# A change to a kernel

A Trainium2 kernel in raw Bass. Each change is traced through the code before it is run; then its result is given, and at the end why.

## The inputs

The reference program's inputs, by name, type and shape:

~~~text
L0_attn_x: float32 [16, 256, 128]
L0_attn_Wq: float32 [128, 128]
L0_attn_Wk: float32 [128, 128]
L0_attn_Wv: float32 [128, 128]
L0_attn_Wp: float32 [128, 128]
L0_attn_bp: float32 [128]
L0_attn_conv_w: float32 [128, 3]
L0_attn_conv_b: float32 [128]
L0_ffn_router_w: float32 [128, 8]
L0_ffn_router_b: float32 [8]
L0_ffn_gate_w: float32 [8, 128, 344]
L0_ffn_up_w: float32 [8, 128, 344]
L0_ffn_down_w: float32 [8, 344, 128]
L0_ffn_sh_gate_w: float32 [128, 344]
L0_ffn_sh_up_w: float32 [128, 344]
L0_ffn_sh_down_w: float32 [344, 128]
~~~

## The kernel

This version passes the check below. Parts that the changes do not touch are left out, as marked.

~~~python
from contextlib import ExitStack
import numpy as np
import concourse.bass as bass
from concourse import mybir
F32 = mybir.dt.float32
F32R = mybir.dt.float32r
I32 = mybir.dt.int32
ALU = mybir.AluOpType
# ... lines 9 to 14 stand in the diff
        self.n, self.k, self.r, self.least = n, k, r, least
    def past(self, depth):
        if isinstance(self.n, int):
            return self.n >= depth
        assert self.least >= depth
        return True
def pipeline(eng, total, lag, ring, step, between=None, loop=True, peeled=1):
    def at(s, r, k, least):
        def turn(d):
            if isinstance(s, int):
                n = s - d
                return Turn(n, n % ring, n // ring, n) if 0 <= n < total else None
            return Turn(s - d, (k - d) % ring, r + (k - d) // ring, least - d)
        return turn
    for s in range(peeled * ring if loop else total):
        step(at(s, 0, s % ring, s))
        if between and s == 0:
            between()
    if loop:
        with eng.Fori(peeled, total // ring) as r:
            for k in range(ring):
                step(at(r * ring + k, r, k, peeled * ring + k))
    for s in range(total, total + lag):
        step(at(s, 0, s % ring, s))
class Chain:
    def __init__(self, eng, sem, start=0):
        self.eng, self.sem, self.n = eng, sem, start
    def link(self, ins):
        self.n = self.n + 1
        ins.then_inc(self.sem, 1)
        self.eng.wait_ge(self.sem, self.n)
def build(nc, x, wqT, wkvT, wpT, bp, conv_w, conv_b, router_w, router_b,
          gate_w, up_w, down_w, sh_gate_w, sh_up_w, sh_down_w, out, slots, pair_out):
    B, S, D = x.shape
    NT = B * S // P
    G = 4
    NG = NT // G
    GT = G * P
    BG = GT // S
    TB = S // P
    HEADS = 16
    HD = D // HEADS
    E, _, F = gate_w.shape
    FC = [P, P, F - 2 * P]
# ... lines 59 to 64 stand in the diff
    EPS = 1e-5
    assert D == P and len(FC) == 3 and 0 < FC[2] <= P and TILES % 8 == 0
    with ExitStack() as ctx:
        def sb(name, shape, dt=F32):
            return ctx.enter_context(nc.sbuf_tensor(name, shape, dt))
        def sem(name):
            return ctx.enter_context(nc.semaphore(name))
        acc = sb("acc", [P, NT, D])
        rec = sb("rec", [P, NT, REC])
        xT = sb("xT", [P, NT * P])
        W = sb("W", [P, E + 1, WCOLS], F32R)
        stage = sb("stage", [P, 2, GU + NC * P])
        split = sb("split", [P, 8192], F32R)
        work = sb("work", [P, 8392])
        ident = sb("ident", [P, P])
        head_rows = sb("head_rows", [P, HEADS])
        head_block = sb("head_block", [P, HEADS, HD])
        before = sb("before", [P, P])
# ... lines 83 to 86 left out
        router_sb = sb("router_sb", [P, E])
        rbias = sb("rbias", [P, E])
        bpb = sb("bpb", [P, D])
        cw = sb("cw", [P, 3])
        cb = sb("cb", [P, 1])
        pad = sb("pad", [P, REC])
# ... lines 93 to 98 stand in the diff
        tile_no = sb("tile_no", [P, TILES])
        mv = sb("mv", [P, NT, 2])
        small = sb("small", [P, 14, NT])
        cols = sb("cols", [P, 6, E])
# ... lines 103 to 109 stand in the diff
                n = int(np.prod(shape))
                v = base[:, at[0]:at[0] + n]
                at[0] += n
# ... lines 113 to 118 left out
        qT = take(2, GT)
# ... lines 120 to 129 left out
        L = take(NT, E)
        ex = take(NT, E)
        first = take(NT, E)
        second = take(NT, E)
        chosen = take(NT, E)
        L2 = take(NT, E)
        tmp = take(NT, E)
        upto = take(E, NT)
# ... lines 138 to 144 stand in the diff
        y_s = take(G, D)
        take = area(work)
        FP = NC * P
# ... lines 148 to 150 left out
        y_buf = take(4, D)
        xs = stage[:, :, :].rearrange("p a b -> p (a b)")[:, 0:8 * REC].rearrange("p (t w) -> p t w", w=REC)
        take = area(split)
        xh_s = take(2, GT)
        xl_s = take(2, GT)
# ... lines 156 to 158 left out
        xh_e = take(2, D)
# ... lines 160 to 165 left out
        def w_down(e):
            return W[:, e, 2 * GU:WCOLS].rearrange("p (c w) -> p c w", c=NC)
        PS = ctx.enter_context(nc.psum_tensor("PS", [P, 8, 512], F32))
        kv_psum = PS[:, 1:3, :].rearrange("p b (t w) -> p (b t) w", w=2 * D)
        consts_in = sem("consts_in")
        x_in = [sem(f"x_in{j}") for j in range(NG)]
        pool_const = sem("pool_const")
        masks_ready = sem("masks_ready")
        pad_ready = sem("pad_ready")
        slots_cleared = sem("slots_cleared")
# ... lines 176 to 181 stand in the diff
        xn_ready = sem("xn_ready")
# ... lines 183 to 192 stand in the diff
        counts_mm = sem("counts_mm")
        routed = sem("routed")
        tiles_ready = sem("tiles_ready")
        spread = sem("spread")
# ... lines 197 to 217 left out
        sh_xh = sem("sh_xh")
        sh_xl = sem("sh_xl")
        sh_gu_mm = sem("sh_gu_mm")
# ... lines 221 to 224 left out
        sh_y_mm = sem("sh_y_mm")
        sh_y_act = sem("sh_y_act")
        sh_step = sem("sh_step")
        sh_added = sem("sh_added")
        h_clear = sem("h_clear")
        xs_in = [sem(f"xs_in{j}") for j in range(2)]
        ex_xT_mm = sem("ex_xT_mm")
        ex_xh = sem("ex_xh")
        ex_xl = sem("ex_xl")
        ex_gu_mm = sem("ex_gu_mm")
# ... lines 235 to 241 left out
        meta_step = sem("meta_step")
        meta_ready = sem("meta_ready")
        ex_y = sem("ex_y")
        sends = sem("sends")
        sp_loads = sem("sp_loads")
        act_holds = sem("act_holds")
        y_sent = [sem(f"y_sent{j}") for j in range(4)]
        pair_in = [sem(f"pair_in{j}") for j in range(4)]
        fin_step = sem("fin_step")
        fin_ready = sem("fin_ready")
# ... lines 252 to 256 left out
        N_CONST = 8
        @block.sync
        def _(sp):
            for g in range(NG):
                sp.dma_start(acc[:, G * g:G * g + G, :], x_rows[:, G * g:G * g + G, :]).then_inc(x_in[g], 16)
            def load_weights(gate, up, down, k):
                sp.dma_start(stage[:, k, 0:F], gate).then_inc(stage_in[k], 16)
                sp.dma_start(stage[:, k, F:GU], up).then_inc(stage_in[k], 16)
                d = stage[:, k, GU:].rearrange("p (c w) -> p c w", c=NC)
                sp.dma_start(d[:, 0:2, :], down[0:2 * P, :].rearrange("(c p) w -> p c w", p=P)).then_inc(stage_in[k], 16)
                sp.dma_start(d[0:FC[2], 2, :], down[2 * P:F, :]).then_inc(stage_in[k], 16)
            sp.wait_ge(stage_clear, 1)
            load_weights(sh_gate_w, sh_up_w, sh_down_w, 0)
            load_weights(gate_w[0], up_w[0], down_w[0], 1)
            sp.wait_ge(pad_ready, 1)
            sp.dma_start(slot_rows, pad[:, :].unsqueeze(1).to_broadcast([P, TILES, REC])).then_inc(slots_cleared, 16)
            for e in range(1, E):
                sp.wait_ge(w_split, e)
                load_weights(gate_w[e], up_w[e], down_w[e], (e + 1) % 2)
            sp.wait_ge(w_split, E + 1)
            sp.wait_ge(spread, 16 * 2 * NT)
            def xs_load(turn):
                t = turn(0)
                if t.past(2):
                    sp.wait_ge(ex_xT_mm, 4 * t.n - 4)
                    sp.sem_inc(sp_loads, 1)
                    sp.wait_ge(meta_ready, t.n - 1)
                    sp.sem_inc(sp_loads, 1)
                sp.dma_start(xs[:, 4 * t.k:4 * t.k + 4, :],
                             slot_rows[:, bass.ds(t.n * 4, 4), :]).then_inc(xs_in[t.k], 16)
            pipeline(sp, TILES // 4, 0, 2, xs_load)
            for j in range(4):
                sp.wait_ge(y_sent[j], 16 * TILES // 4)
            pair = pair_out.rearrange("(t p) d -> p t d", p=P)
            Q = NT // 4
# ... lines 292 to 298 stand in the diff
                sp.dma_start(out_rows[:, j * Q:(j + 1) * Q, :], acc[:, j * Q:(j + 1) * Q, :]).then_inc(stored, 16)
            sp.wait_ge(stored, 64)
        @block.gpsimd
        def _(pool):
            c = Chain(pool, pool_const)
            pool.memset(stage[:, :, GU + 2 * P:], 0.0).then_inc(stage_clear, 1)
# ... lines 305 to 314 stand in the diff
                                      base=0, pattern=[[-HD, HEADS]], channel_multiplier=1))
            c.link(pool.affine_select(out=head_rows[:, :], in_=head_rows[:, :], compare_op=ALU.is_ge, fill=0.0,
                                      base=HD - 1, pattern=[[HD, HEADS]], channel_multiplier=-1))
            pool.tensor_copy(head_block[:, :, :], head_rows[:, :].unsqueeze(2).to_broadcast([P, HEADS, HD]))
            c.link(pool.memset(before[:, :], 1.0))
            c.link(pool.affine_select(out=before[:, :], in_=before[:, :], compare_op=ALU.is_gt, fill=0.0,
                                      base=0, pattern=[[1, P]], channel_multiplier=-1))
            c.link(pool.memset(same_expert[:, :, :], 1.0))
# ... lines 323 to 359 stand in the diff
            pe.wait_ge(consts_in, 16 * N_CONST)
            def norm_step(turn):
                if t := turn(0):
                    pe.wait_ge(xn_ready, t.n + 1)
# ... lines 364 to 384 stand in the diff
                nc.tensor.matmul(PS[:, 6, 0:NT * E], before[:, :], m, start=True, stop=True)
                nc.tensor.matmul(PS[:, 6, NT * E:2 * NT * E], ones[:, :], m, start=True, stop=True).then_inc(counts_mm, 1)
            def attention_step(turn):
# ... lines 388 to 426 left out
                if t := turn(2):
                    pe.wait_ge(at_ready, t.n + 1)
                    if t.past(1):
                        pe.wait_ge(proj_added, t.n)
                    for j in range(G):
                        m = nc.tensor.matmul(PS[:, 7, j * D:(j + 1) * D], atT[:, t.k, j * P:(j + 1) * P], wp_sb[:, :],
# ... lines 433 to 439 stand in the diff
                nc.tensor.matmul(out_ap, lh, rl, start=False, stop=False)
                return nc.tensor.matmul(out_ap, ll, rh, start=False, stop=True)
            def shared_step(turn):
                gu, y = turn(1), turn(2)
                for c in range(NC):
                    if gu:
                        par = (gu.k + c) % 2
                        if c == 0:
                            pe.wait_ge(sh_xl, gu.n + 1)
                        if gu.past(1) or c >= 2:
                            pe.wait_ge(sh_h, gu.n * NC + c - 1)
                        for which in range(2):
                            a = which * F + c * P
                            m = products(PS[0:FC[c], 2 * which + par, :],
# ... lines 454 to 463 stand in the diff
                        m.then_inc(sh_y_mm, 1)
            def down(out_ap, wd, hidden):
                for c in range(NC):
                    nc.tensor.matmul(out_ap, hidden(c, 0), wd[0:FC[c], c, :], start=(c == 0), stop=False)
                    m = nc.tensor.matmul(out_ap[:, 0:D], hidden(c, 1), wd[0:FC[c], c, 0:P],
                                         start=False, stop=(c == NC - 1))
# ... lines 470 to 475 stand in the diff
                    tile_expert[0:1, bass.ds(first, 4)], engines=(mybir.EngineType.PE,), min_val=0, max_val=E - 1,
                    skip_runtime_bounds_check_because="a count of seven comparisons")[1])
            known = {}
            def expert_step(turn):
                if t := turn(1):
                    if t.k == 7:
# ... lines 482 to 487 stand in the diff
                        pe.wait_ge(ex_h, t.n - 1)
                    p = t.k % 2
                    g, u = PS[:, p, 0:F], PS[:, 2 + p, 0:F]
                    nc.tensor.matmul(g, xh_e[:, p, :], w[:, 0:F], start=True, stop=False)
                    nc.tensor.matmul(g, xh_e[:, p, :], w[:, GU:GU + F], start=False, stop=False)
                    nc.tensor.matmul(u, xh_e[:, p, :], w[:, F:GU], start=True, stop=False)
# ... lines 494 to 505 stand in the diff
                        pe.wait_ge(ex_hl, t.n - 1)
                    p = t.k % 2
                    for c in range(NC):
                        m = nc.tensor.transpose(PS[:, 4 + p, c * P:(c + 1) * P], h_e[:, p, c * P:(c + 1) * P], ident[:, :])
                    m.then_inc(ex_hT_mm, 1)
                if t := turn(3):
                    wd = W[:, bass.ds(known[t.k], 1), 2 * GU:WCOLS].rearrange("p e (c w) -> p (e c) w", c=NC)
                    pe.wait_ge(ex_hl, t.n + 1)
                    if t.past(1):
                        pe.wait_ge(ex_y, t.n)
# ... lines 516 to 520 left out
        def _(act):
            for dst, src in ((wq_sb, wqT), (wkv_sb, wkvT), (wp_sb, wpT), (cw, conv_w), (router_sb, router_w)):
                act.dma_start(dst[:, :], src).then_inc(consts_in, 16)
# ... lines 524 to 543 stand in the diff
                    if t.past(2):
                        act.wait_ge(num_mm, t.n - 1)
                    nc.scalar.activation(qT[:, t.k, :], PS[:, 0, :], ACT.Relu, scale=-1.0).then_inc(act_step, 1)
                    act.wait_ge(act_step, 2 * t.n + 1)
                    nc.scalar.activation(qT[:, t.k, :], qT[:, t.k, :], ACT.Exp, scale=-1.0).then_inc(q_act, 1)
# ... lines 549 to 553 left out
                    nc.scalar.copy(vb[:, t.k * G:(t.k + 1) * G, 0:D], kv_psum[:, :, D:2 * D]).then_inc(v_act, 1)
                    act.wait_ge(act_step, 2 * t.n + 2)
                    nc.scalar.activation(kk, kk, ACT.Exp, scale=-1.0).then_inc(k_act, 1)
                if t := turn(0):
                    act.dma_start(xr[:, t.k, :], xT[:, bass.ds(t.n * GT, GT)]).then_inc(xr_in[t.k], 16)
                if t := turn(1):
                    if t.past(2):
                        act.wait_ge(at_ready, t.n - 1)
                        act.sem_inc(act_holds, 1)
                    nc.scalar.activation(loc[:, t.k, :], xT[:, bass.ds(t.n * GT, GT)], ACT.Identity,
                                         bias=cb[:, 0:1], scale=cw[:, 1:2]).then_inc(loc_act, 1)
# ... lines 565 to 578 stand in the diff
                        act.wait_ge(sh_gu_mm, m + 1)
# ... lines 580 to 612 stand in the diff
                    if t.past(2):
                        act.wait_ge(ex_y_mm, t.n - 1)
                    nc.scalar.copy(hh_e[:, p, :], PS[:, 4 + p, 0:FP]).then_inc(ex_hh, 1)
                if t := turn(3):
                    p = t.k % 2
                    act.wait_ge(ex_y_mm, t.n + 1)
                    act.wait_ge(meta_ready, 2 * t.r + t.k // 4 + 1)
                    if t.past(2):
                        act.wait_ge(ex_y, t.n - 1)
                    nc.scalar.activation(y_half[:, p, :], PS[:, 7, P:2 * P], ACT.Copy,
                                         scale=wslot[:, t.k:t.k + 1]).then_inc(ex_y_act, 1)
            pipeline(act, TILES, 3, 8, expert_step)
        @block.vector
        def _(dve):
# ... lines 627 to 636 left out
            veps, std, r, t1, t2, rstd = (small[:, i, :] for i in range(6))
            c.link(V.tensor_scalar(veps, mv[:, :, 1], EPS, None, ALU.add))
            assert c.n == NORM_VAR
            dve.wait_ge(std_ready, 1)
            c.link(V.reciprocal(r, std))
            c.link(V.tensor_tensor(t1, r, r, ALU.mult))
# ... lines 643 to 660 stand in the diff
            c.link(V.tensor_tensor(L, PS[:, 4, 0:NT * E].rearrange("p (t e) -> p t e", e=E), by_expert(rbias[:, :]), ALU.add))
            c.link(V.tensor_reduce(m1, L, AX.X, ALU.max))
# ... lines 663 to 684 stand in the diff
            c.link(V.tensor_tensor(w2, p2, t2, ALU.mult))
            c.link(V.tensor_tensor(t1, i1, i2, ALU.is_lt))
# ... lines 687 to 696 stand in the diff
            c.link(V.tensor_tensor_scan(upto.rearrange(flat), same_expert[:, :, :].rearrange(flat),
                                        totals.rearrange(flat), 0.0, ALU.mult, ALU.add))
            n_tiles, ends, base = cols[:, 0, :], cols[:, 1, :], cols[:, 2, :]
# ... lines 700 to 708 left out
            c.link(V.tensor_tensor(pos, PS[:, 6, 0:NT * E].rearrange("p (t e) -> p t e", e=E),
                                   upto.rearrange("p e t -> p t e"), ALU.add))
            c.link(V.tensor_tensor(pos, pos, chosen, ALU.mult))
# ... lines 712 to 727 stand in the diff
            def attention_step(turn):
                if t := turn(1):
# ... lines 730 to 732 left out
                    V.scalar_tensor_tensor(l3[:, :, 1:S], x3[:, :, 0:S - 1], cw[:, 0:1], l3[:, :, 1:S],
                                           ALU.mult, ALU.add).then_inc(conv_step, 1)
                    dve.wait_ge(conv_step, t.n + 1)
                    V.scalar_tensor_tensor(l3[:, :, 0:S - 1], x3[:, :, 1:S], cw[:, 2:3], l3[:, :, 0:S - 1],
                                           ALU.mult, ALU.add).then_inc(loc_ready, 1)
                if t := turn(0):
                    dve.wait_ge(q_act, t.n + 1)
                    V.scalar_tensor_tensor(qT[:, t.k, :], PS[:, 0, :], 0.0, qT[:, t.k, :],
                                           ALU.max, ALU.add).then_inc(q_ready, 1)
                if t := turn(1):
# ... lines 743 to 749 left out
                    V.tensor_tensor(km[:, :, D:D + HEADS], st[:, :, D:D + 1].to_broadcast([P, BG, HEADS]),
                                    head_rows[:, :].unsqueeze(1).to_broadcast([P, BG, HEADS]), ALU.mult).then_inc(kvm_ready, 1)
                if t := turn(2):
# ... lines 753 to 756 left out
                    V.tensor_tensor(atT[:, t.k, :], PS[:, 6, :], loc[:, t.k, :], ALU.add).then_inc(at_ready, 1)
                if t := turn(0):
                    dve.wait_ge(k_act, t.n + 1)
                    kk = kb[:, t.k * G:(t.k + 1) * G, :]
                    V.scalar_tensor_tensor(kk, kv_psum[:, :, 0:D], 0.0, kk, ALU.max, ALU.add).then_inc(k_ready, 1)
                if t := turn(1):
# ... lines 763 to 767 left out
                    V.reciprocal(rden, den).then_inc(num_step, 1)
# ... lines 769 to 777 left out
                if t := turn(2):
                    dve.wait_ge(proj_mm, t.n + 1)
# ... lines 780 to 791 stand in the diff
                        dve.wait_ge(sh_silu, m + 1)
# ... lines 793 to 832 stand in the diff
                    p = t.k % 2
                    V.tensor_tensor(xl_e[:, p, :], PS[:, 6, 0:P], xh_e[:, p, :].bitcast(F32),
                                    ALU.subtract).then_inc(ex_xl, 1)
                if t := turn(1):
# ... lines 837 to 840 left out
                    V.tensor_tensor(h_e[:, p, 0:F], PS[:, 2 + p, 0:F], silu_e[:, p, :], ALU.mult).then_inc(ex_h, 1)
                if t := turn(2):
                    p = t.k % 2
                    dve.wait_ge(ex_hh, t.n + 1)
                    V.tensor_tensor(hl_e[:, p, :], PS[:, 4 + p, 0:FP], hh_e[:, p, :].bitcast(F32),
# ... lines 846 to 853 stand in the diff
                    V.scalar_tensor_tensor(y_buf[:, t.k % 4, :], PS[:, 7, 0:P],
                                           wslot[:, t.k:t.k + 1], y_half[:, p, :], ALU.mult, ALU.add).then_inc(ex_y, 1)
            pipeline(dve, TILES, 3, 8, expert_step)
            Q = NT // 4
            for j in range(4):
                dve.wait_ge(pair_in[j], 32)
                a = acc[:, j * Q:(j + 1) * Q, :]
# ... lines 861 to 867 stand in the diff
def kernel(**inputs):
    import concourse.bacc as bacc
# ... lines 870 to 872 left out
    def dram(name, a):
        a = np.ascontiguousarray(a)
        arrays[name] = a
        return nc.dram_tensor(name, a.shape, mybir.dt.from_np(a.dtype), kind="ExternalInput").ap()
# ... lines 877 to 884 left out
    slots = nc.dram_tensor("slots", (n_slots, d + 4), F32, kind="Internal").ap()
    pair_out = nc.dram_tensor("pair_out", (2 * tokens + n_slots, d), F32, kind="Internal").ap()
# ... lines 887 to 889 left out
~~~

## The check

Each version is built for the chip and then run in the instruction-level simulator with its race detector on. The run must end, and the outputs must be finite and agree with the reference within bounds. A version can fail by a data race, a semaphore race, a deadlock, NaN or inf, wrong values, a read of memory that it has not written, or a refusal by the build. The simulator fills memory that was never written with NaN and refuses most reads of bytes that still belong to an earlier tile.

## Change 1, to the kernel above

~~~diff
--- before.py
+++ after.py
@@ -9,6 +9,7 @@
 ACT = mybir.ActivationFunctionType
 AX = mybir.AxisListType
 P = 128
+BY_ACT = [0, 1, 4, 5]
 NORM_VAR = 3
 class Turn:
     def __init__(self, n, k, r, least):
@@ -59,6 +60,7 @@
     NC = len(FC)
     TILES = NT * 2 + E
     REC = D + 4
+    LOW, ROW, HIGH = slice(0, 2 + D), slice(2, 2 + D), slice(2, REC)
     GU = 2 * F
     WCOLS = 2 * GU + NC * 2 * P
     TOK = NT * P
@@ -93,6 +95,8 @@
         slot_id = sb("slot_id", [P, TILES])
         same_expert = sb("same_expert", [P, E, NT])
         expert_id = sb("expert_id", [P, E])
+        expert_id_up = sb("expert_id_up", [P, E])
+        tile_ends = sb("tile_ends", [P, 2, TILES])
         tile_expert = sb("tile_expert", [P, TILES], I32)
         slot_lo = sb("slot_lo", [P, NT], I32)
         slot_hi = sb("slot_hi", [P, NT], I32)
@@ -103,7 +107,7 @@
         counts_i = sb("counts_i", [P, 2, E], I32)
         dest = sb("dest", [P, 8], I32)
         wslot = sb("wslot", [P, 8])
-        meta = sb("meta", [P, 6, 4])
+        meta = sb("meta", [P, 2, 4])
         def area(base):
             at = [0]
             def take(*shape):
@@ -138,7 +142,6 @@
         pos = first
         totals = second.rearrange("p t e -> p (t e)").rearrange("p (e t) -> p e t", e=E)
         stats = work[:, routing_at:routing_at + NT * 6].rearrange("p (t s) -> p t s", s=6)
-        lgT = qT[0:E, :, :]
         take = area(work)
         silu_s = take(2, GT)
         h_s = take(2, GT)
@@ -176,6 +179,7 @@
         stage_in = [sem(f"stage_in{j}") for j in range(2)]
         stage_clear = sem("stage_clear")
         w_high = sem("w_high")
+        w_high_act = sem("w_high_act")
         w_split = sem("w_split")
         ln_step = sem("ln_step")
         std_ready = sem("std_ready")
@@ -183,10 +187,9 @@
         bias_added = sem("bias_added")
         xT_mm = sem("xT_mm")
         xT_out = sem("xT_out")
-        lg_mm = sem("lg_mm")
-        lg_out = sem("lg_out")
         logits_mm = sem("logits_mm")
         rt_step = sem("rt_step")
+        tile_step = sem("tile_step")
         shifted = sem("shifted")
         exp_ready = sem("exp_ready")
         chosen_ready = sem("chosen_ready")
@@ -292,7 +295,7 @@
             for j in range(4):
                 sp.dma_start(xT[:, j * Q * P:(j + 1) * Q * P].rearrange("p (t d) -> p t d", d=D),
                              pair[:, j * Q:(j + 1) * Q, :]).then_inc(pair_in[j], 16)
-                sp.dma_start(rec[:, j * Q:(j + 1) * Q, 0:D],
+                sp.dma_start(rec[:, j * Q:(j + 1) * Q, ROW],
                              pair[:, NT + j * Q:NT + (j + 1) * Q, :]).then_inc(pair_in[j], 16)
             for j in range(4):
                 sp.wait_ge(fin_ready, j + 1)
@@ -305,10 +308,11 @@
             c.link(pool.memset(ident[:, :], 0.0))
             c.link(pool.affine_select(out=ident[:, :], in_=ident[:, :], compare_op=ALU.not_equal, fill=1.0,
                                       base=0, pattern=[[-1, P]], channel_multiplier=1))
-            c.link(pool.memset(pad[:, 0:D], 0.0))
-            c.link(pool.memset(pad[:, D:D + 1], float(2 * TOK)))
-            c.link(pool.memset(pad[:, D + 1:D + 2], -1.0))
-            pool.memset(pad[:, D + 2:REC], 0.0).then_inc(pad_ready, 1)
+            c.link(pool.memset(pad[:, ROW], 0.0))
+            for i in (0, REC - 2):
+                c.link(pool.memset(pad[:, i:i + 1], float(TOK)))
+                c.link(pool.memset(pad[:, i + 1:i + 2], 0.0))
+            pool.sem_inc(pad_ready, 1)
             pool.memset(ones[:, :], 1.0)
             c.link(pool.memset(head_rows[:, :], 1.0))
             c.link(pool.affine_select(out=head_rows[:, :], in_=head_rows[:, :], compare_op=ALU.is_ge, fill=0.0,
@@ -323,37 +327,60 @@
             pool.memset(same_expert[:, :, 0:1], 0.0)
             exact = {"allow_small_or_imprecise_dtypes": True}
             pool.iota(expert_id[:, :], [[1, E]], base=0, channel_multiplier=0, **exact)
+            pool.iota(expert_id_up[:, :], [[1, E]], base=E, channel_multiplier=0, **exact)
             pool.iota(tile_no[:, :], [[1, TILES]], base=0, channel_multiplier=0, **exact)
             pool.iota(slot_id[:, :], [[P, TILES]], base=0, channel_multiplier=1, **exact)
             pool.memset(vb[:, :, D:D + 1], 1.0)
-            pool.iota(rec[:, :, D], [[P, NT]], base=0, channel_multiplier=1, **exact).then_inc(masks_ready, 1)
+            pool.iota(rec[:, :, 0], [[P, NT]], base=-TOK, channel_multiplier=1, **exact)
+            pool.iota(rec[:, :, REC - 2], [[P, NT]], base=0, channel_multiplier=1, **exact).then_inc(masks_ready, 1)
+            by_pool = 0
             for n in range(E + 1):
+                if n == 4:
+                    pool.wait_ge(consts_in, 16 * N_CONST)
+                    pool.wait_ge(xn_ready, NG)
+                    pool.tensor_tensor(acc[:, :, :], acc[:, :, :], bpb[:, :].unsqueeze(1).to_broadcast([P, NT, D]),
+                                       ALU.add).then_inc(bias_added, 1)
                 k, e = n % 2, (n - 1) % (E + 1)
                 pool.wait_ge(stage_in[k], 64 * (n // 2 + 1))
                 d, d_in = w_down(e), stage[:, k, GU:].rearrange("p (c w) -> p c w", c=NC)
-                pool.tensor_copy(W[:, e, 0:GU], stage[:, k, 0:GU])
-                pool.tensor_copy(d[:, :, 0:P], d_in).then_inc(w_high, 1)
-                pool.wait_ge(w_high, n + 1)
+                if n in BY_ACT:
+                    pool.wait_ge(w_high_act, BY_ACT.index(n) + 1)
+                else:
+                    pool.tensor_copy(W[:, e, 0:GU], stage[:, k, 0:GU])
+                    pool.tensor_copy(d[:, :, 0:P], d_in).then_inc(w_high, 1)
+                    by_pool += 1
+                    pool.wait_ge(w_high, by_pool)
                 pool.tensor_tensor(W[:, e, GU:2 * GU], stage[:, k, 0:GU], W[:, e, 0:GU].bitcast(F32), ALU.subtract)
                 pool.tensor_tensor(d[:, :, P:2 * P], d_in, d[:, :, 0:P].bitcast(F32), ALU.subtract).then_inc(w_split, 1)
-            pool.wait_ge(consts_in, 16 * N_CONST)
-            pool.wait_ge(xn_ready, NG)
-            pool.tensor_tensor(acc[:, :, :], acc[:, :, :], bpb[:, :].unsqueeze(1).to_broadcast([P, NT, D]),
-                               ALU.add).then_inc(bias_added, 1)
             pool.wait_ge(routed, 1)
             pool.wait_ge(slots_cleared, 16)
             for t in range(NT):
-                for at in (slot_lo, slot_hi):
-                    pool.indirect_dma_start(out=slots, out_offset=bass.IndirectOffsetOnAxis(ap=at[:, t:t + 1], axis=0),
-                                            in_=rec[:, t, :], in_offset=None).then_inc(spread, 16)
+                for at, part in ((slot_lo, LOW), (slot_hi, HIGH)):
+                    pool.indirect_dma_start(out=slots.rearrange("n (a b) -> (n a) b", b=2), out_offset=bass.IndirectOffsetOnAxis(ap=at[:, t:t + 1], axis=0),
+                                            in_=rec[:, t, part], in_offset=None).then_inc(spread, 16)
             def send(turn):
-                t = turn(0)
-                pool.wait_ge(ex_y, t.n + 1)
-                pool.sem_inc(sends, 1)
-                pool.indirect_dma_start(out=pair_out,
-                                        out_offset=bass.IndirectOffsetOnAxis(ap=dest[:, t.k:t.k + 1], axis=0),
-                                        in_=y_buf[:, t.k % 4, :], in_offset=None).then_inc(y_sent[t.k % 4], 16)
-            pipeline(pool, TILES, 0, 8, send)
+                if t := turn(0):
+                    pool.wait_ge(xs_in[t.k], 16 * (t.r + 1))
+                    c = Chain(pool, meta_step, t.n * 4)
+                    four = slice(4 * t.k, 4 * t.k + 4)
+                    m4 = xs[:, four, :]
+                    pool.tensor_tensor(wslot[:, four], m4[:, :, 1], m4[:, :, REC - 1], ALU.add)
+                    c.link(pool.tensor_tensor(place, m4[:, :, 0], m4[:, :, REC - 2], ALU.add))
+                    c.link(pool.tensor_single_scalar(none, place, float(2 * TOK), ALU.is_ge))
+                    c.link(pool.tensor_tensor(none, none, slot_id[:, bass.ds(t.n * 4, 4)], ALU.mult))
+                    c.link(pool.tensor_tensor(place, place, none, ALU.add))
+                    pool.tensor_copy(dest[:, four], place).then_inc(meta_ready, 1)
+                if t := turn(1):
+                    pool.wait_ge(meta_ready, t.n + 1)
+                    for j in range(4):
+                        pool.wait_ge(ex_y, 4 * t.n + j + 1)
+                        pool.sem_inc(sends, 1)
+                        k = 4 * t.k + j
+                        pool.indirect_dma_start(out=pair_out,
+                                                out_offset=bass.IndirectOffsetOnAxis(ap=dest[:, k:k + 1], axis=0),
+                                                in_=y_buf[:, j, :], in_offset=None).then_inc(y_sent[j], 16)
+            place, none = meta[:, 0, :], meta[:, 1, :]
+            pipeline(pool, TILES // 4, 1, 2, send)
         @block.tensor
         def _(pe):
             pe.wait_ge(masks_ready, 1)
@@ -364,21 +391,15 @@
                     if t.past(2):
                         pe.wait_ge(xT_out, t.n - 1)
                     for j in range(G):
-                        m = nc.tensor.transpose(PS[:, t.k, j * P:(j + 1) * P], rec[:, t.n * G + j, 0:D], ident[:, :])
+                        m = nc.tensor.transpose(PS[:, t.k, j * P:(j + 1) * P], rec[:, t.n * G + j, ROW], ident[:, :])
                     m.then_inc(xT_mm, 1)
                 if t := turn(1):
                     pe.wait_ge(xT_out, t.n + 1)
-                    if t.past(2):
-                        pe.wait_ge(lg_out, t.n - 1)
-                    nc.tensor.matmul(PS[0:E, 2 + t.k, :], router_sb[:, :], xT[:, bass.ds(t.n * GT, GT)],
-                                     start=True, stop=True).then_inc(lg_mm, 1)
-                if t := turn(2):
-                    pe.wait_ge(lg_out, t.n + 1)
-                    for j in range(G):
-                        m = nc.tensor.matmul(PS[:, 4, bass.ds((t.n * G + j) * E, E)], lgT[:, t.k, j * P:(j + 1) * P],
-                                             ident[0:E, 0:E], start=True, stop=True)
+                    for j in range(t.n * G, t.n * G + G):
+                        m = nc.tensor.matmul(PS[:, 4, j * E:(j + 1) * E], xT[:, j * P:(j + 1) * P], router_sb[:, :],
+                                             start=True, stop=True)
                     m.then_inc(logits_mm, 1)
-            pipeline(pe, NG, 2, 2, norm_step, loop=False)
+            pipeline(pe, NG, 1, 2, norm_step, loop=False)
             def count_tokens():
                 pe.wait_ge(chosen_ready, 1)
                 m = chosen.rearrange("p t e -> p (t e)")
@@ -433,7 +454,7 @@
                                              start=True, stop=True)
                     m.then_inc(proj_mm, 1)
             pipeline(pe, NG, 2, 2, attention_step, between=count_tokens, peeled=2)
-            pe.wait_ge(w_split, E + 1)
+            pe.wait_ge(w_split, 1)
             def products(out_ap, left, right):
                 (lh, ll), (rh, rl) = left, right
                 nc.tensor.matmul(out_ap, lh, rh, start=True, stop=False)
@@ -454,10 +475,10 @@
                                          (W[:, E, a:a + FC[c]], W[:, E, GU + a:GU + a + FC[c]]),
                                          (xh_s[:, gu.k, :], xl_s[:, gu.k, :]))
                         m.then_inc(sh_gu_mm, 1)
-                    if c == 1 and y:
+                    if c == NC - 1 and y:
                         pe.wait_ge(sh_hl, y.n * NC + NC)
-                        if y.past(1):
-                            pe.wait_ge(sh_added, y.n)
+                        if y.past(2):
+                            pe.wait_ge(sh_added, y.n - 1)
                         for j in range(G):
                             m = down(PS[:, 4 + 2 * y.k + j // 2, (j % 2) * 2 * P:(j % 2 + 1) * 2 * P], w_down(E),
                                      lambda c, h, j=j: (hh_s, hl_s)[h][0:FC[c], y.k * NC + c, j * P:(j + 1) * P])
@@ -470,6 +491,7 @@
                 return m
             pipeline(pe, NG, 2, 2, shared_step, peeled=2)
             pe.wait_ge(tiles_ready, 1)
+            pe.wait_ge(w_split, E + 1)
             pe.wait_ge(h_clear, 1)
             def experts_of(first):
                 return list(nc.values_load_multi_w_load_instructions(
@@ -482,6 +504,13 @@
                         known.update(enumerate(experts_of(t.n - 3), 4))
                     if t.k % 4 == 0:
                         known.update(enumerate(experts_of(t.n), t.k))
+                if t := turn(0):
+                    pe.wait_ge(xs_in[t.k // 4], 16 * (t.r + 1))
+                    if t.past(1):
+                        pe.wait_ge(ex_xl, t.n)
+                    nc.tensor.transpose(PS[:, 6, 0:P], xs[:, t.k, 0:D],
+                                        ident[:, :]).then_inc(ex_xT_mm, 1)
+                if t := turn(1):
                     w = W[:, bass.ds(known[t.k], 1), 0:2 * GU].rearrange("p e w -> p (e w)")
                     pe.wait_ge(ex_xl, t.n + 1)
                     if t.past(2):
@@ -494,12 +523,6 @@
                     nc.tensor.matmul(u, xh_e[:, p, :], w[:, GU + F:2 * GU], start=False, stop=False)
                     nc.tensor.matmul(g, xl_e[:, p, :], w[:, 0:F], start=False, stop=True)
                     nc.tensor.matmul(u, xl_e[:, p, :], w[:, F:GU], start=False, stop=True).then_inc(ex_gu_mm, 1)
-                if t := turn(0):
-                    pe.wait_ge(xs_in[t.k // 4], 16 * (t.r + 1))
-                    if t.past(1):
-                        pe.wait_ge(ex_xl, t.n)
-                    nc.tensor.transpose(PS[:, 6, 0:P], xs[:, t.k, 0:D],
-                                        ident[:, :]).then_inc(ex_xT_mm, 1)
                 if t := turn(2):
                     pe.wait_ge(ex_h, t.n + 1)
                     if t.past(2):
@@ -524,20 +547,26 @@
             act.dma_start(cb[:, :], conv_b.unsqueeze(1)).then_inc(consts_in, 16)
             act.dma_start(rbias[:, :], router_b.partition_broadcast(P)).then_inc(consts_in, 16)
             act.dma_start(bpb[:, :], bp.partition_broadcast(P)).then_inc(consts_in, 16)
+            def high_parts(turns):
+                for n in turns:
+                    act.wait_ge(stage_in[n % 2], 64 * (n // 2 + 1))
+                    e = (n - 1) % (E + 1)
+                    nc.scalar.copy(W[:, e, 0:GU], stage[:, n % 2, 0:GU])
+                    nc.scalar.copy(w_down(e)[:, :, 0:P],
+                                   stage[:, n % 2, GU:].rearrange("p (c w) -> p c w", c=NC)).then_inc(w_high_act, 1)
+            high_parts(BY_ACT[:2])
             act.wait_ge(ln_step, NORM_VAR)
             nc.scalar.activation(small[:, 1, :], small[:, 0, :], ACT.Sqrt).then_inc(std_ready, 1)
             def norm_step(turn):
                 if t := turn(0):
                     act.wait_ge(xT_mm, t.n + 1)
                     nc.scalar.copy(xT[:, bass.ds(t.n * GT, GT)], PS[:, t.k, :]).then_inc(xT_out, 1)
-                if t := turn(1):
-                    act.wait_ge(lg_mm, t.n + 1)
-                    if t.past(2):
-                        act.wait_ge(logits_mm, t.n - 1)
-                    nc.scalar.copy(lgT[:, t.k, :], PS[0:E, 2 + t.k, :]).then_inc(lg_out, 1)
-            pipeline(act, NG, 1, 2, norm_step, peeled=2)
+            pipeline(act, NG, 0, 2, norm_step)
+            high_parts(BY_ACT[2:])
             act.wait_ge(shifted, 1)
             nc.scalar.activation(ex, ex, ACT.Exp).then_inc(exp_ready, 1)
+            act.wait_ge(shifted, 2)
+            nc.scalar.activation(small[:, 5, :], small[:, 5, :], ACT.Exp).then_inc(exp_ready, 1)
             def attention_step(turn):
                 if t := turn(1):
                     act.wait_ge(q_mm, t.n + 1)
@@ -565,14 +594,14 @@
             act.wait_ge(xT_out, NG)
             pipeline(act, NG, 1, 2, attention_step, peeled=2)
             act.wait_ge(proj_mm, NG)
-            act.wait_ge(w_split, E + 1)
             y_psum = [PS[:, 4 + 2 * k:6 + 2 * k, :].rearrange("p b (t w) -> p (b t) w", w=2 * P) for k in range(2)]
             def shared_step(turn):
-                if t := turn(0):
-                    if t.past(2):
-                        act.wait_ge(sh_gu_mm, NC * (t.n - 1))
-                    nc.scalar.copy(xh_s[:, t.k, :], xT[:, bass.ds(t.n * GT, GT)]).then_inc(sh_xh, 1)
-                gu, y = turn(1), turn(2)
+                if t := turn(3):
+                    act.wait_ge(sh_y_mm, t.n + 1)
+                    if t.past(1):
+                        act.wait_ge(sh_added, t.n)
+                    nc.scalar.copy(y_s, y_psum[t.k][:, :, P:2 * P]).then_inc(sh_y_act, 1)
+                gu, before_gu = turn(1), turn(2)
                 for c in range(NC):
                     if gu:
                         par, m = (gu.k + c) % 2, gu.n * NC + c
@@ -580,33 +609,31 @@
                         if gu.past(1) or c >= 2:
                             act.wait_ge(sh_h, m - 1)
                         nc.scalar.activation(silu_s[0:FC[c], par, :], PS[0:FC[c], par, :], ACT.Silu).then_inc(sh_silu, 1)
-                    high = (gu, c - 1) if c else (y, NC - 1)
-                    if high[0]:
-                        t, c1 = high
+                    t, c1 = (gu, c - 1) if c else (before_gu, NC - 1)
+                    if t:
                         act.wait_ge(sh_h, t.n * NC + c1 + 1)
                         if t.past(2):
                             act.wait_ge(sh_y_mm, t.n - 1)
                         nc.scalar.copy(hh_s[0:FC[c1], t.k * NC + c1, :], h_s[0:FC[c1], (t.k + c1) % 2, :]).then_inc(sh_hh, 1)
-                    if c == 1 and y:
-                        act.wait_ge(sh_y_mm, y.n + 1)
-                        if y.past(1):
-                            act.wait_ge(sh_added, y.n)
-                        nc.scalar.copy(y_s, y_psum[y.k][:, :, P:2 * P]).then_inc(sh_y_act, 1)
-            pipeline(act, NG, 2, 2, shared_step, peeled=3)
+                    if c == 0 and (t := turn(0)):
+                        if t.past(2):
+                            act.wait_ge(sh_gu_mm, NC * (t.n - 1))
+                        nc.scalar.copy(xh_s[:, t.k, :], xT[:, bass.ds(t.n * GT, GT)]).then_inc(sh_xh, 1)
+            pipeline(act, NG, 3, 2, shared_step, peeled=2)
             act.wait_ge(sh_added, NG)
             def expert_step(turn):
+                if t := turn(0):
+                    act.wait_ge(ex_xT_mm, t.n + 1)
+                    if t.past(2):
+                        act.wait_ge(ex_gu_mm, t.n - 1)
+                    p = t.k % 2
+                    nc.scalar.copy(xh_e[:, p, :], PS[:, 6, 0:P]).then_inc(ex_xh, 1)
                 if t := turn(1):
                     p = t.k % 2
                     act.wait_ge(ex_gu_mm, t.n + 1)
                     if t.past(2):
                         act.wait_ge(ex_h, t.n - 1)
                     nc.scalar.activation(silu_e[:, p, :], PS[:, p, 0:F], ACT.Silu).then_inc(ex_silu, 1)
-                if t := turn(0):
-                    act.wait_ge(ex_xT_mm, t.n + 1)
-                    if t.past(2):
-                        act.wait_ge(ex_gu_mm, t.n - 1)
-                    p = t.k % 2
-                    nc.scalar.copy(xh_e[:, p, :], PS[:, 6, 0:P]).then_inc(ex_xh, 1)
                 if t := turn(2):
                     p = t.k % 2
                     act.wait_ge(ex_hT_mm, t.n + 1)
@@ -643,18 +670,17 @@
             c.link(V.tensor_tensor(t2, t1, veps, ALU.mult))
             c.link(V.tensor_scalar(t1, t2, -0.5, 1.5, ALU.mult, ALU.add))
             c.link(V.tensor_tensor(rstd, r, t1, ALU.mult))
-            with dve.Fori(0, NG) as g:
-                for j in range(G):
-                    t = g * G + j
-                    m = V.tensor_scalar(rec[:, bass.ds(t, 1), 0:D], acc[:, bass.ds(t, 1), :],
-                                        mv[:, bass.ds(t, 1), 0], rstd[:, bass.ds(t, 1)], ALU.subtract, ALU.mult)
-                m.then_inc(xn_ready, 1)
+            for t in range(NT):
+                m = V.tensor_scalar(rec[:, t, ROW], acc[:, t, :], mv[:, t, 0:1], rstd[:, t:t + 1],
+                                    ALU.subtract, ALU.mult)
+                if t % G == G - 1:
+                    m.then_inc(xn_ready, 1)
             c = Chain(dve, rt_step)
             def by_token(v):
                 return v.unsqueeze(2).to_broadcast([P, NT, E])
             def by_expert(v):
                 return v.unsqueeze(1).to_broadcast([P, NT, E])
-            (m1, i1, m2, i2, ssum, rsum, p1, p2, t1, t2, w1, w2, hi, lo) = (small[:, i, :] for i in range(14))
+            (m1, i1, m2, i2, ssum, e2, p1, p2, t1, t2, w1, w2, hi, lo) = (small[:, i, :] for i in range(14))
             dve.wait_ge(masks_ready, 1)
             dve.wait_ge(consts_in, 16 * N_CONST)
             dve.wait_ge(logits_mm, NG)
@@ -663,22 +689,19 @@
             V.tensor_tensor(ex, L, by_token(m1), ALU.subtract).then_inc(shifted, 1)
             def largest(values, m, i, mask):
                 c.link(V.tensor_tensor(tmp, values, by_token(m), ALU.is_equal))
-                c.link(V.tensor_scalar(tmp, tmp, -float(E), float(E), ALU.mult, ALU.add))
-                c.link(V.tensor_tensor(tmp, tmp, by_expert(expert_id[:, :]), ALU.add))
+                c.link(V.scalar_tensor_tensor(tmp, tmp, -float(E), by_expert(expert_id_up[:, :]), ALU.mult, ALU.add))
                 c.link(V.tensor_reduce(i, tmp, AX.X, ALU.min))
                 c.link(V.tensor_tensor(mask, by_expert(expert_id[:, :]), by_token(i), ALU.is_equal))
             largest(L, m1, i1, first)
             c.link(V.scalar_tensor_tensor(L2, first, -3.0e38, L, ALU.mult, ALU.add))
             c.link(V.tensor_reduce(m2, L2, AX.X, ALU.max))
+            V.tensor_tensor(e2, m2, m1, ALU.subtract).then_inc(shifted, 1)
             largest(L2, m2, i2, second)
             V.tensor_tensor(chosen, first, second, ALU.add).then_inc(chosen_ready, 1)
-            dve.wait_ge(exp_ready, 1)
+            dve.wait_ge(exp_ready, 2)
             c.link(V.tensor_reduce(ssum, ex, AX.X, ALU.add))
-            c.link(V.reciprocal(rsum, ssum))
-            c.link(V.tensor_tensor(ex, ex, by_token(rsum), ALU.mult))
-            for mask, p in ((first, p1), (second, p2)):
-                c.link(V.tensor_tensor(tmp, ex, mask, ALU.mult))
-                c.link(V.tensor_reduce(p, tmp, AX.X, ALU.add))
+            c.link(V.reciprocal(p1, ssum))
+            c.link(V.tensor_tensor(p2, e2, p1, ALU.mult))
             c.link(V.scalar_tensor_tensor(t1, p1, 1e-20, p2, ALU.add, ALU.add))
             c.link(V.reciprocal(t2, t1))
             c.link(V.tensor_tensor(w1, p1, t2, ALU.mult))
@@ -687,10 +710,10 @@
             c.link(V.tensor_tensor(t2, i1, i2, ALU.is_gt))
             c.link(V.tensor_tensor(p1, w1, t1, ALU.mult))
             c.link(V.tensor_tensor(p2, w2, t2, ALU.mult))
-            c.link(V.tensor_tensor(rec[:, :, D + 2], p1, p2, ALU.add))
+            c.link(V.tensor_tensor(rec[:, :, 1], p1, p2, ALU.add))
             c.link(V.tensor_tensor(p1, w1, t2, ALU.mult))
             c.link(V.tensor_tensor(p2, w2, t1, ALU.mult))
-            c.link(V.tensor_tensor(rec[:, :, D + 3], p1, p2, ALU.add))
+            c.link(V.tensor_tensor(rec[:, :, REC - 1], p1, p2, ALU.add))
             dve.wait_ge(counts_mm, 1)
             c.link(V.tensor_copy(totals, PS[:, 6, NT * E:2 * NT * E].rearrange("p (t e) -> p e t", e=E)))
             flat = "p e t -> p (e t)"
@@ -712,16 +735,9 @@
             c.link(V.tensor_reduce(hi, pos, AX.X, ALU.max))
             c.link(V.tensor_reduce(lo, pos, AX.X, ALU.add))
             c.link(V.tensor_tensor(lo, lo, hi, ALU.subtract))
-            V.tensor_copy(rec[:, :, D + 1], hi)
-            V.tensor_copy(slot_hi[:, :], hi)
-            V.tensor_copy(slot_lo[:, :], lo).then_inc(routed, 1)
-            at, nxt = L2.rearrange("p t e -> p (t e)")[:, 0:TILES], L.rearrange("p t e -> p (t e)")[:, 0:TILES]
-            c.link(V.tensor_scalar(at, tile_no[:, :], ends[:, 0:1], None, ALU.is_ge))
-            for e in range(1, E - 1):
-                c.link(V.scalar_tensor_tensor(nxt, tile_no[:, :], ends[:, e:e + 1], at, ALU.is_ge, ALU.add))
-                at, nxt = nxt, at
-            V.tensor_copy(tile_expert[:, :], at).then_inc(tiles_ready, 1)
-            dve.wait_ge(tiles_ready, 1)
+            V.tensor_scalar(slot_hi[:, :], hi, float(REC // 2), 1.0, ALU.mult, ALU.add)
+            V.tensor_scalar(slot_lo[:, :], lo, float(REC // 2), None, ALU.mult).then_inc(routed, 1)
+            dve.wait_ge(routed, 1)
             dve.wait_ge(bias_added, 1)
             num_psum = [PS[:, 4 + b, 0:2 * (D + HEADS)].rearrange("p (t w) -> p t w", t=2) for b in range(2)]
             seq = "p (b s) -> p b s"
@@ -780,12 +796,22 @@
                     a = acc[:, bass.ds(t.n * G, G), :].rearrange("p t d -> p (t d)")
                     V.tensor_tensor(a, PS[:, 7, :], a, ALU.add).then_inc(proj_added, 1)
             pipeline(dve, NG, 2, 2, attention_step, peeled=2)
+            c = Chain(dve, tile_step)
+            at, nxt = tile_ends[:, 0, :], tile_ends[:, 1, :]
+            c.link(V.tensor_scalar(at, tile_no[:, :], ends[:, 0:1], None, ALU.is_ge))
+            for e in range(1, E - 1):
+                c.link(V.scalar_tensor_tensor(nxt, tile_no[:, :], ends[:, e:e + 1], at, ALU.is_ge, ALU.add))
+                at, nxt = nxt, at
+            V.tensor_copy(tile_expert[:, :], at).then_inc(tiles_ready, 1)
             def shared_step(turn):
-                gu, y = turn(1), turn(2)
-                if t := turn(0):
-                    dve.wait_ge(sh_xh, t.n + 1)
-                    V.tensor_tensor(xl_s[:, t.k, :], xT[:, bass.ds(t.n * GT, GT)], xh_s[:, t.k, :].bitcast(F32),
-                                    ALU.subtract).then_inc(sh_xl, 1)
+                if t := turn(3):
+                    dve.wait_ge(sh_y_act, t.n + 1)
+                    a = acc[:, bass.ds(t.n * G, G), :]
+                    V.tensor_tensor(a, PS[:, 4 + 2 * t.k:6 + 2 * t.k, :].rearrange("p b (t w) -> p (b t) w", w=2 * P)[:, :, 0:P],
+                                    a, ALU.add).then_inc(sh_step, 1)
+                    dve.wait_ge(sh_step, t.n + 1)
+                    V.tensor_tensor(a, a, y_s, ALU.add).then_inc(sh_added, 1)
+                gu, before_gu = turn(1), turn(2)
                 for c in range(NC):
                     if gu:
                         par, m, f = (gu.k + c) % 2, gu.n * NC + c, FC[c]
@@ -793,40 +819,18 @@
                         if gu.past(1) or c >= 2:
                             dve.wait_ge(sh_hl, m - 1)
                         V.tensor_tensor(h_s[0:f, par, :], PS[0:f, 2 + par, :], silu_s[0:f, par, :], ALU.mult).then_inc(sh_h, 1)
-                    low = (gu, c - 1) if c else (y, NC - 1)
-                    if low[0]:
-                        t, c1 = low
+                    t, c1 = (gu, c - 1) if c else (before_gu, NC - 1)
+                    if t:
                         dve.wait_ge(sh_hh, t.n * NC + c1 + 1)
                         V.tensor_tensor(hl_s[0:FC[c1], t.k * NC + c1, :], h_s[0:FC[c1], (t.k + c1) % 2, :],
                                         hh_s[0:FC[c1], t.k * NC + c1, :].bitcast(F32), ALU.subtract).then_inc(sh_hl, 1)
-                    if c == 1 and y:
-                        dve.wait_ge(sh_y_act, y.n + 1)
-                        a = acc[:, bass.ds(y.n * G, G), :]
-                        V.tensor_tensor(a, PS[:, 4 + 2 * y.k:6 + 2 * y.k, :].rearrange("p b (t w) -> p (b t) w", w=2 * P)[:, :, 0:P],
-                                        a, ALU.add).then_inc(sh_step, 1)
-                        dve.wait_ge(sh_step, y.n + 1)
-                        V.tensor_tensor(a, a, y_s, ALU.add).then_inc(sh_added, 1)
-            pipeline(dve, NG, 2, 2, shared_step, peeled=2)
+                    if c == 0 and (t := turn(0)):
+                        dve.wait_ge(sh_xh, t.n + 1)
+                        V.tensor_tensor(xl_s[:, t.k, :], xT[:, bass.ds(t.n * GT, GT)], xh_s[:, t.k, :].bitcast(F32),
+                                        ALU.subtract).then_inc(sh_xl, 1)
+            pipeline(dve, NG, 3, 2, shared_step, peeled=2)
             dve.wait_ge(sh_added, NG)
             V.memset(h_e[:, :, F:FP], 0.0).then_inc(h_clear, 1)
-            LINKS = 8
-            def slot_data(t):
-                dve.wait_ge(xs_in[t.k // 4], 16 * (t.r + 1))
-                n0 = (2 * t.r + t.k // 4) * LINKS
-                c = Chain(dve, meta_step, n0)
-                is_hi, not_hi, a, b, is_pad, d = (meta[:, i, :] for i in range(6))
-                m4 = xs[:, t.k:t.k + 4, :]
-                token, high, wl, wh = (m4[:, :, D + i] for i in range(4))
-                ids = slot_id[:, bass.ds(t.n, 4)]
-                c.link(V.tensor_tensor(is_hi, high, ids, ALU.is_equal))
-                c.link(V.tensor_tensor(not_hi, high, ids, ALU.not_equal))
-                c.link(V.tensor_tensor(a, is_hi, wh, ALU.mult))
-                c.link(V.tensor_tensor(b, not_hi, wl, ALU.mult))
-                c.link(V.tensor_tensor(wslot[:, t.k:t.k + 4], a, b, ALU.add))
-                c.link(V.scalar_tensor_tensor(d, is_hi, float(TOK), token, ALU.mult, ALU.add))
-                c.link(V.tensor_scalar(is_pad, high, 0.0, None, ALU.is_lt))
-                c.link(V.tensor_tensor(is_pad, is_pad, ids, ALU.mult))
-                V.tensor_tensor(dest[:, t.k:t.k + 4], d, is_pad, ALU.add).then_inc(meta_ready, 1)
             def expert_step(turn):
                 if t := turn(0):
                     dve.wait_ge(ex_xh, t.n + 1)
@@ -846,8 +850,6 @@
                                     ALU.subtract).then_inc(ex_hl, 1)
                 if t := turn(3):
                     p = t.k % 2
-                    if t.k % 4 == 0:
-                        slot_data(t)
                     dve.wait_ge(ex_y_act, t.n + 1)
                     if t.past(4):
                         dve.wait_ge(y_sent[t.k % 4], 16 * (2 * t.r + t.k // 4))
@@ -861,7 +863,7 @@
                 V.tensor_tensor(a, a, xT[:, j * Q * P:(j + 1) * Q * P].rearrange("p (t d) -> p t d", d=D),
                                 ALU.add).then_inc(fin_step, 1)
                 dve.wait_ge(fin_step, j + 1)
-                V.tensor_tensor(a, a, rec[:, j * Q:(j + 1) * Q, 0:D], ALU.add).then_inc(fin_ready, 1)
+                V.tensor_tensor(a, a, rec[:, j * Q:(j + 1) * Q, ROW], ALU.add).then_inc(fin_ready, 1)
 _SHAPES = [("L0_attn_bp", None), ("L0_attn_conv_w", None), ("L0_attn_conv_b", None), ("L0_ffn_router_w", None),
            ("L0_ffn_router_b", None), ("L0_ffn_gate_w", None), ("L0_ffn_up_w", None), ("L0_ffn_down_w", None),
            ("L0_ffn_sh_gate_w", None), ("L0_ffn_sh_up_w", None), ("L0_ffn_sh_down_w", None)]
~~~

### Trace

1. Hunks in order.
- `BY_ACT`, and slices LOW (0:130), ROW (2:130), HIGH (2:132) with D=128, REC=132.
- New `expert_id_up`, `tile_ends`; `meta` shrinks; `lgT` goes. New sems `w_high_act`, `tile_step`; `lg_mm`, `lg_out` go.
- The final load and add on `rec` use ROW. `pad` gets a new layout.
- Pool: iotas on `rec` columns 0 and 130, weight splits shared with Act, bias moved to n==4, the scatter split in two parts, slot metadata moved into `send`.
- PE: logits direct from xT; the w_split wait is 1; the y matmul moves to c==NC-1; the expert transpose block moves ahead of gate/up.
- Act: `high_parts`, a second Exp, shared and expert reorder.
- DVE: norm unrolled, routing math shortened, slot indices scaled, the tile_expert chain moved after attention, `slot_data` removed.

2. Record layout, writers. `rec[:, t, ROW]` takes the normalised row in columns 2..129. `rec[:, :, 0]` is token-TOK, `rec[:, :, 1]` the low weight, column 130 the token, column 131 the high weight. Pad rows hold TOK, 0, 128 zeros, TOK, 0. Pool's scatter reads no column before its writer: it waits `routed`, which the DVE raises after its masks_ready wait, for the iotas, and after the rt_step chain, for the weights.

3. Scatter. The view has rows of 2 elements, so slot s starts at index 66s; `slot_lo` = 66·lo and `slot_hi` = 66·hi+1. LOW lands in columns 0..129 of its slot and HIGH in 2..131. Even the last slot ends at element 131, in bounds. So in every filled slot of `slots`, the activation row sits in columns 2..129.

4. Metadata. For a low slot, place = (token-TOK)+TOK = token and weight = w+0. For a high slot, place = TOK+token. For a pad slot, place = 2·TOK, `none` = 1 and the slot id is added. All three match the old destinations. Four links per batch agree with `Chain(pool, meta_step, t.n * 4)`.

5. Who reads xs? Pool reads columns 0, 1, 130 and 131, as in step 4. The PE block in `expert_step` is `nc.tensor.transpose(PS[:, 6, 0:P], xs[:, t.k, 0:D], ident[:, :])`. Under the old layout 0:D was the row. Is there an offset hidden in xs? `xs = stage[...][:, 0:8 * REC].rearrange("p (t w) -> p t w", w=REC)` has none, and the load copies whole records from `slot_rows`. For a low slot the transpose therefore takes token-TOK, w, row[0..125]; for a high slot TOK, 0, row[0..125]. Feature 0 becomes a number of magnitude up to TOK, feature 1 a weight or 0, the remaining features are shifted by two, and the last two are lost. Those bytes are all written, so nothing reads NaN.

6. Follow it on: xh_e and xl_e take PS bank 6, gate and up multiply it by `W`, Silu and the product follow, then y_buf goes to pair_out and is added into `acc`. Every routed expert output is wrong by a large amount, yet still finite in fp32. The other row readers, the norm transpose and the final loads, did move to ROW; this one did not.

7. Split sharing between Act and Pool. Turn n=0: Act waits stage_in[0] ≥ 64, copies, and w_high_act reaches 1; Pool waits for 1 and subtracts. n=2 uses w_high ≥ 1 (by_pool=1), n=3 needs 2, n=4 needs w_high_act ≥ 3, n=5 needs 4. Act waits stage_in[0] ≥ 192 for n=4, which needs sp past `w_split` 3, given by Pool's n=2. For n=5 sp needs w_split 4, from Pool's n=3, which precedes the bias block. Pool's xn_ready wait depends on std_ready, which Act issues after its turns 0 and 1. No cycle. Stage reuse waits on w_split, which follows Act's copies.

8. Routing math. p1 = 1/ssum because exp(0)=1, and p2 = exp(m2-m1)·p1. `small[:, 5, :]` also held rstd, whose last reader is earlier on the same DVE queue and is covered by the DVE's `logits_mm` wait, since PE waited `xn_ready` first. Act waits shifted 2 before the Exp and DVE waits exp_ready 2. Index selection: equal gives id+E-E = id, otherwise id+E, as before. Logits have lhsT xT [128, 128] and rhs [128, E], giving token rows in bank 4, ordered by xT_out.

9. Shared pipeline. At step s, PE's y is for group s-2 and needs sh_hl 3(s-2)+3, supplied at DVE's c==0 of step s. It also needs sh_added ≥ s-3, from group s-4 at DVE step s-1. Peeled 2 gives least 4, so turn(3).past(1) sees 1 and turn(2).past(2) sees 2: both assertions hold. Act's y_s overwrite waits sh_added ≥ t.n. PE waits only w_split 1 here, and the shared weights are e=E, turn n=0.

10. Expert order. PE's transpose of tile s waits ex_xl ≥ s; Act's xh for s waits ex_gu_mm ≥ s-1, issued in PE step s-1. Then DVE xl of s; gate/up of s-1 comes right after the transpose on PE and waits ex_xl ≥ s, the xl of tile s-1. It runs without a cycle.

11. `dest` is rewritten for batch n just after the sends of batch n-2 were issued, with no y_sent wait. Could a send still be using the old offsets? The Trainium skill, in its GPSIMD reference, says an instruction completes only when all eight cores have finished their share, and that Q7 cores generate the descriptors. The meta_step waits come between, so the generating cores have passed the send before the copy into `dest`. How the race detector attributes the offset read is not shown, so this stays a small risk. `wslot` is covered: Pool waited for ex_y of batch n-2, and DVE reads after ex_y_act, which follows Act's meta_ready wait.

12. Weighing. The certain fault on every schedule is `xs[:, t.k, 0:D]` against records whose row starts at column 2. The `dest` reuse is only a possible race. The forecast is a run that ends with finite outputs far from the reference.

Verdict before the run: it gives wrong values (chance of passing: 3 in 100).

### Result

The version failed with a data race.

~~~text
RaceCondition: Single-core race (core 0)
WRITE(meta) without proper synchronization with prior op READ(meta) which is Pool instruction #128, but this WRITE is only synchronized with Pool instructions through #127.
Prior Instruction I-465 :  PL TensorCopy wait:S[meta_step]>=4 out=[dt.int32@dest_set:[[8, 128], [1, 4]]] in=[dt.float32@meta_set:[[8, 128], [1, 4]]]  update:S[meta_ready]++1
Current Instruction I-468 :  PL TensorTensor out=[dt.float32@meta_set:[[8, 128], [1, 4]]] in=[dt.float32@stage_set+528:[[2144, 128], [132, 4]], dt.float32@stage_set+658:[[2144, 128], [132, 4]]] op=AluOpType.add  update:S[meta_step]++1
~~~

## Trying a fix

The message sets a Pool read of `meta`, I-465, against a Pool write of it, I-468. I-465 waits `meta_step` >= 4 and copies `place` into `dest`: the end of batch 0. I-468 reads `stage` at 528 = 4·132 and 658 = 528 + 130, so it writes `place` for batch 1. In `send`, `turn(0)` of batch 1 comes before `turn(1)` waits `meta_ready` for batch 0, and the four links stop before the copy, hence "through #127". The change's new order and single `place` set this off. A repair must wait for the previous batch's `meta_ready` before the first write, keeping the order of sends. The same slip threatens `dest`: its reuse after two batches lacks the `y_sent` order that the old code had. Step 5's `0:D` transpose needs `ROW` too.

~~~diff
--- before.py
+++ after.py
@@ -362,4 +362,6 @@
                 if t := turn(0):
                     pool.wait_ge(xs_in[t.k], 16 * (t.r + 1))
+                    if t.past(1):
+                        pool.wait_ge(meta_ready, t.n)
                     c = Chain(pool, meta_step, t.n * 4)
                     four = slice(4 * t.k, 4 * t.k + 4)
@@ -370,4 +372,7 @@
                     c.link(pool.tensor_tensor(none, none, slot_id[:, bass.ds(t.n * 4, 4)], ALU.mult))
                     c.link(pool.tensor_tensor(place, place, none, ALU.add))
+                    if t.past(2):
+                        for j in range(4):
+                            pool.wait_ge(y_sent[j], 16 * (t.n - 1))
                     pool.tensor_copy(dest[:, four], place).then_inc(meta_ready, 1)
                 if t := turn(1):
@@ -509,5 +514,5 @@
                     if t.past(1):
                         pe.wait_ge(ex_xl, t.n)
-                    nc.tensor.transpose(PS[:, 6, 0:P], xs[:, t.k, 0:D],
+                    nc.tensor.transpose(PS[:, 6, 0:P], xs[:, t.k, ROW],
                                         ident[:, :]).then_inc(ex_xT_mm, 1)
                 if t := turn(1):
~~~

Batch n now waits `meta_ready` >= n, which batch n-1's copy supplies, so the read of `place` is finished. Before `dest` is reused, each `y_sent[j]` must reach 16(n-1); those sends were issued one step earlier, so no cycle arises. In the loop `least` is 2 or 3, which satisfies both `past` assertions. `ROW` restores the expert inputs. The remaining risk is a later race or value fault that the early stop hid. Chance of passing: 85 in 100.

The patched version passed the check.

The patched version passed, which confirms the `meta_ready` wait as a cure; it was not run on a chip. The cause's "must wait" is too strong: two `place`/`none` pairs, picked by `t.k`, would separate the batches too. `ROW` mends the shifted input. Neither it nor the `y_sent` waits was run alone. Those waits may be more order than the check needs.

## Why change 1 failed

The rule is the message's: between compute instructions such as these two, a write needs a wait or an explicit drain covering the earlier read, even on one engine. In the passing kernel DVE reused `meta` too; there `ex_y_act`, issued after Act's own `meta_ready` wait, covered the last read. The second rule is plain layout: every reader of a record must use the columns that its writer fills.

On a chip the `meta` pair looks harmless: the Trainium skill's GPSIMD page has a core start the next instruction after finishing its share, and both operands span 128 partitions with no printed start offset, so the same core reads and then writes.

The trace in hindsight. What step 4 says holds, but it stops short. It counted "Four links per batch" and passed the metadata, but never looked at the fifth dependent instruction, the copy into `dest`, or ran a second batch over the shared `meta`. Writing out s=0 and s=1 of `send` would have shown copy, then `wslot` add, then `place` write, with no `meta_ready` wait between.

Step 11 came near: it looked at `dest` and never at `meta`. It also let `meta_step` waits, which count later compute instructions, vouch for an earlier DMA's offset read. The patched version waits for `y_sent` there, but no run tested whether the check needs it.

The fault of steps 5 and 6 is real by the code, and the patched version cures it. Its wrong values were never seen in a run, since the race came first. Step 12 ranked it first without a check of same-engine reuse.

To carry over. When a scratch chain moves to another engine and repeats per batch, check that a wait or an explicit drain covers the last unlinked read before the next write of the bytes it reads, since the checker demands it even on one engine; list the old waits, including those through other engines, that gave this cover.
